# A change to a kernel

A Trainium2 kernel in Tile for eight cores. Each change is traced through the code before it is run; then its result is given, and at the end why.

## The inputs

From the reference program:

~~~python
kernel_name = 'mk_hybrid_d1_jaxref_r8_591ad9'
~~~

The reference program's inputs, by name, type and shape, before any split over the cores:

~~~text
L0_attn_a_hidden_states: bfloat16 [8, 512, 128]
L0_attn_a_ln_weight: bfloat16 [128]
L0_attn_a_ln_bias: bfloat16 [128]
L0_attn_a_k_weight: bfloat16 [512, 128]
L0_attn_a_q_weight: bfloat16 [512, 128]
L0_attn_a_bias: bfloat16 [128]
L0_attn_b_w_qkv: bfloat16 [384, 128]
L0_attn_b_w_out: bfloat16 [128, 128]
L0_ffn_gate_w: bfloat16 [128, 8]
L0_ffn_gate_b: bfloat16 [8]
L0_ffn_w1: bfloat16 [8, 128, 512]
L0_ffn_b1: bfloat16 [8, 512]
L0_ffn_w2: bfloat16 [8, 512, 128]
L0_ffn_b2: bfloat16 [8, 128]
L0_ffn_ws1: bfloat16 [128, 512]
L0_ffn_bs1: bfloat16 [512]
L0_ffn_ws2: bfloat16 [512, 128]
L0_ffn_bs2: bfloat16 [128]
~~~

## The kernel

This version passes the check below. Lines that stand in the diff are not repeated here, as marked.

~~~python
import contextlib
import math
import concourse.bass as bass
from concourse import mybir
F32 = mybir.dt.float32
F16 = mybir.dt.float16
BF16 = mybir.dt.bfloat16
U32 = mybir.dt.uint32
AF = mybir.ActivationFunctionType
OP = mybir.AluOpType
ET = mybir.EngineType
# ... lines 12 to 17 stand in the diff
    nc = tc.nc
    x_d = ins["L0_attn_a_hidden_states"]
    out_d = outs[0]
    with contextlib.ExitStack() as st:
# ... lines 22 to 28 stand in the diff
        st.enter_context(tc.manual_schedule(engines={ET.Activation, ET.PE, ET.SP}))
        def ctile(shape, dt, name):
            return cp.tile(shape, dt, name=name)
        def wtile(shape, dt, name):
            return wp.tile(shape, dt, name=name)
        x_nat = ctile([128, 4, 128], BF16, "x_nat")
        k_nat = ctile([128, 4, 128], BF16, "k_nat")
        q_sb = ctile([128, 4, 128], BF16, "q_sb")
        w1_sb = ctile([128, 9, 512], BF16, "w1_sb")
        w1b = ctile([128, 9, 512], BF16, "w1b")
        w1p = ctile([128, 9, 512], BF16, "w1p")
        w2_sb = ctile([128, 9, 4, 128], BF16, "w2_sb")
# ... lines 41 to 47 stand in the diff
        lnb = ctile([128, 128], BF16, "lnb")
# ... lines 49 to 56 stand in the diff
        ld(x_nat[:], x_d[:].rearrange("b (p n) h -> p (b n) h", n=4))
# ... lines 58 to 81 stand in the diff
        idh = ctile([128, 128], F16, "idh")
        idb = ctile([128, 128], BF16, "idb")
        iota8 = ctile([128, 8], F32, "iota8")
        bmask = ctile([128, 128], F32, "bmask")
# ... lines 86 to 92 stand in the diff
                                fill=0.0, base=0, pattern=[[-8, 16], [0, 8]], channel_multiplier=1)
        nc.gpsimd.affine_select(out=bm3, in_=bm3, compare_op=OP.is_ge, fill=0.0,
                                base=7, pattern=[[8, 16], [0, 8]], channel_multiplier=-1)
        def cbias(v, name):
            t = ctile([128, 1], F32, name)
            nc.vector.memset(t[:], v)
# ... lines 99 to 126 stand in the diff
            for i in range(n):
                nc.tensor.transpose(pt[:, i * 128:(i + 1) * 128], src[:, i, :], ident[:])
            o = wtile([128, n * 128], dt, tag)
            nc.vector.tensor_copy(o[:], pt[:])
# ... lines 131 to 443 stand in the diff
~~~

## The check

Each version is built for the chip and then run in the instruction-level simulator with its race detector on. The run must end, and the outputs must be finite and agree with the reference within bounds. A version can fail by a data race, a semaphore race, a deadlock, NaN or inf, wrong values, a read of memory that it has not written, or a refusal by the build. The simulator fills memory that was never written with NaN and refuses most reads of bytes that still belong to an earlier tile. Tile gives a tile its slot at its first write; tiles of one tag take their slots in the order in which the code first writes them, while other ready work may be reordered; a deadlock over slots is found when the kernel is built. The race detector takes semaphore waits and drains, with what follows from them, as order. Queue order serves between TensorE's matmuls and transposes, except in the row-tile case below; on another engine it does not order a compute instruction's write after an earlier compute instruction's read, whatever the distance. It also counts as data races, when nothing orders them, two engines on one PSUM bank and 32-partition quadrant, reads included; two matmuls from different row tiles of one tiling mode into one bank and quadrant; and two Pool instructions in which different Q7 cores both read or both write the same 16 partitions, the cores being counted from each operand's start partition. A wait on an engine's compute instruction covers its earlier compute instructions. Most reads of SBUF or PSUM bytes last written under another tensor's name are refused, padding included.

## Change 1, to the kernel above

~~~diff
--- before.py
+++ after.py
@@ -12,6 +12,8 @@
 PSUM = bass.MemoryType.PSUM
 EXPERTS = [8, 0, 1, 2, 3, 4, 5, 6, 7]
 QC = math.pi / 4 + 1e-6
+CH = [[0], [1, 2], [3]]
+NCH = len(CH)
 def input_shard_spec():
     return {"L0_attn_a_hidden_states": (("core_a", "core_b", "hbm"), None, None)}
 def kernel(tc, ins, outs):
@@ -22,7 +24,7 @@
         cp = st.enter_context(tc.tile_pool(name="const", bufs=1))
         wp = st.enter_context(tc.tile_pool(name="work", bufs=1))
         rp = st.enter_context(tc.tile_pool(name="rot", bufs=2))
-        hp = st.enter_context(tc.tile_pool(name="hrot", bufs=3))
+        hp = st.enter_context(tc.tile_pool(name="hrot", bufs=4))
         pmm = st.enter_context(tc.tile_pool(name="pmm", bufs=2, space=PSUM))
         py = st.enter_context(tc.tile_pool(name="py", bufs=2, space=PSUM))
         pmisc = st.enter_context(tc.tile_pool(name="pmisc", bufs=2, space=PSUM))
@@ -41,7 +43,7 @@
         b2_sb = ctile([9, 128], BF16, "b2_sb")
         gw_sb = ctile([128, 8], BF16, "gw_sb")
         gwb = ctile([128, 8], BF16, "gwb")
-        gwp = ctile([128, 8], F16, "gwp")
+        gwp = ctile([128, 8], BF16, "gwp")
         wqkv_nat = ctile([128, 3, 128], BF16, "wqkv_nat")
         wout_nat = ctile([128, 128], BF16, "wout_nat")
         lnw = ctile([128, 128], BF16, "lnw")
@@ -49,8 +51,6 @@
         ab = ctile([128, 128], BF16, "ab")
         ones32 = ctile([128, 128], F32, "ones32")
         nc.vector.memset(ones32[:], 1.0)
-        nc.gpsimd.memset(w1b[0:1, 8, :], 0.0)
-        nc.gpsimd.memset(gwb[0:1, :], 0.0)
         def row(d):
             return d.rearrange("(o h) -> o h", o=1)
         ld = nc.sync.dma_start
@@ -58,24 +58,25 @@
         nc.scalar.dma_start(k_nat[:], ins["L0_attn_a_k_weight"][:].rearrange("(p k) h -> p k h", k=4))
         ld(lnw[:], row(ins["L0_attn_a_ln_weight"][:]).broadcast_to([128, 128]))
         ld(lnb[:], row(ins["L0_attn_a_ln_bias"][:]).broadcast_to([128, 128]))
-        ld(gw_sb[1:128, :], ins["L0_ffn_gate_w"][1:128, :])
-        ld(gw_sb[0:1, :], row(ins["L0_ffn_gate_b"][:]))
-        ld(gwb[1:128, :], ins["L0_ffn_gate_w"][0:1, :].broadcast_to([127, 8]))
-        ld(w1_sb[1:128, 8, :], ins["L0_ffn_ws1"][1:128, :])
-        ld(w1_sb[0:1, 8, :], row(ins["L0_ffn_bs1"][:]))
-        ld(w1b[1:128, 8, :], ins["L0_ffn_ws1"][0:1, :].broadcast_to([127, 512]))
-        ld(q_sb[:], ins["L0_attn_a_q_weight"][:].rearrange("(p k) h -> p k h", k=4))
-        ld(ab[:], row(ins["L0_attn_a_bias"][:]).broadcast_to([128, 128]))
-        ld(w1_sb[0:1, 0:8, :], ins["L0_ffn_b1"][:].rearrange("(o e) h -> o e h", o=1))
+        ld(w1_sb[0:127, 8, :], ins["L0_ffn_ws1"][0:127, :])
+        ld(w1b[0:127, 8, :], ins["L0_ffn_ws1"][127:128, :].broadcast_to([127, 512]))
         for g in range(2):
             s = slice(4 * g, 4 * g + 4)
-            ld(w1_sb[1:128, s, :], ins["L0_ffn_w1"][s, 1:128, :].rearrange("e d h -> d e h"))
-            ld(w1b[1:128, s, :], ins["L0_ffn_w1"][s, 0, :].rearrange("(o e) h -> o e h", o=1).broadcast_to([127, 4, 512]))
+            ld(w1_sb[0:127, s, :], ins["L0_ffn_w1"][s, 0:127, :].rearrange("e d h -> d e h"))
+            ld(w1b[0:127, s, :], ins["L0_ffn_w1"][s, 127, :].rearrange("(o e) h -> o e h", o=1).broadcast_to([127, 4, 512]))
             if g == 0:
+                ld(q_sb[:], ins["L0_attn_a_q_weight"][:].rearrange("(p k) h -> p k h", k=4))
+                ld(ab[:], row(ins["L0_attn_a_bias"][:]).broadcast_to([128, 128]))
+                ld(w1p[127:128, 8, :], row(ins["L0_ffn_bs1"][:]))
+                ld(w1p[127:128, 0:8, :], ins["L0_ffn_b1"][:].rearrange("(o e) h -> o e h", o=1))
+                ld(gw_sb[0:127, :], ins["L0_ffn_gate_w"][0:127, :])
+                ld(gwb[0:127, :], ins["L0_ffn_gate_w"][127:128, :].broadcast_to([127, 8]))
+                ld(gwp[127:128, :], row(ins["L0_ffn_gate_b"][:]))
                 ld(w2_sb[:, 8], ins["L0_ffn_ws2"][:].rearrange("(k p) h -> p k h", p=128))
-                ld(b2_sb[0:8, :], ins["L0_ffn_b2"][:])
-                ld(b2_sb[8:9, :], row(ins["L0_ffn_bs2"][:]))
-            ld(w2_sb[:, s], ins["L0_ffn_w2"][s].rearrange("e (k p) h -> p e k h", p=128))
+        ld(w2_sb[:, 0:4], ins["L0_ffn_w2"][0:4].rearrange("e (k p) h -> p e k h", p=128))
+        ld(b2_sb[0:8, :], ins["L0_ffn_b2"][:])
+        ld(b2_sb[8:9, :], row(ins["L0_ffn_bs2"][:]))
+        ld(w2_sb[:, 4:8], ins["L0_ffn_w2"][4:8].rearrange("e (k p) h -> p e k h", p=128))
         ld(wqkv_nat[:], ins["L0_attn_b_w_qkv"][:].rearrange("(t p) d -> p t d", p=128))
         ld(wout_nat[:], ins["L0_attn_b_w_out"][:])
         id32 = ctile([128, 128], F32, "id32")
@@ -86,7 +87,7 @@
         nc.gpsimd.affine_select(out=id32[:], in_=ones32[:], compare_op=OP.is_equal, fill=0.0, base=0,
                                 pattern=[[-1, 128]], channel_multiplier=1)
         nc.vector.tensor_copy(idh[:], id32[:])
-        nc.gpsimd.memset(w1b[0:1, 0:8, :], 0.0)
+        nc.vector.tensor_copy(idb[:], id32[:])
         nc.gpsimd.iota(iota8[:], pattern=[[1, 8]], base=0, channel_multiplier=0, allow_small_or_imprecise_dtypes=True)
         bm3 = bmask[:].rearrange("p (h e) -> p h e", e=8)
         nc.gpsimd.affine_select(out=bm3, in_=ones32[:].rearrange("p (h e) -> p h e", e=8), compare_op=OP.is_ge,
@@ -99,28 +100,20 @@
             return t
         bias_rs = cbias(10.0 * math.log(2.0), "bias_rs")
         bias_e17 = cbias(1e-17, "bias_e17")
-        bias_q = cbias(QC, "bias_q")
         mhalf = ctile([128, 4], F32, "mhalf")
         nc.vector.memset(mhalf[:], -0.5)
-        H2 = [slice(0, 2), slice(2, 4)]
-        def rsqrt_ss(out, ss, floor, w, tag):
-            t = wtile([128, w], F32, tag + "t")
-            nc.vector.tensor_scalar(t[:], ss, floor, 2.0 ** 20, op0=OP.max, op1=OP.mult)
-            t2 = wtile([128, w], F32, tag + "u")
-            nc.scalar.activation(t2[:], t[:], AF.Ln)
-            nc.scalar.activation(out, t2[:], AF.Exp, bias=bias_rs[:], scale=-0.5)
-        def stats(src, tag):
-            stt = wtile([128, 2, 6], F32, tag + "st")
-            mv = wtile([128, 2, 2], F32, tag + "mv")
-            for n in range(2):
+        def stats(src, nt, tag):
+            stt = wtile([128, nt, 6], F32, tag + "st")
+            mv = wtile([128, nt, 2], F32, tag + "mv")
+            for n in range(nt):
                 nc.vector.bn_stats(stt[:, n, :], src[:, n, :])
                 nc.vector.bn_aggr(mv[:, n, :], stt[:, n, :])
             return mv
-        def rstd_pool(mv, tag):
-            v = wtile([128, 2], F32, tag + "ve")
+        def rstd_pool(mv, nt, tag):
+            v = wtile([128, nt], F32, tag + "ve")
             nc.vector.tensor_scalar(v[:], mv[:, :, 1], 1e-5, None, op0=OP.add)
-            r = wtile([128, 2], F32, tag + "rs")
-            nc.gpsimd.tensor_tensor(r[:], v[:], mhalf[:, 0:2], OP.pow)
+            r = wtile([128, nt], F32, tag + "rs")
+            nc.gpsimd.tensor_tensor(r[:], v[:], mhalf[:, 0:nt], OP.pow)
             return r
         def transposes(src, n, dt, ident, tag):
             pt = pmisc.tile([128, n * 128], dt, tag="misc", name=tag + "p")
@@ -131,313 +124,340 @@
             return o
         nc.scalar.preload_act_table_set("natural_log_exp_and_others")
         junk = rp.tile([128, 128], BF16, name="junk")
-        z = [None, None]
-        mv1 = [stats(x_nat[:, H2[h], :], f"l1{h}") for h in range(2)]
-        for h in range(2):
-            rl = wtile([128, 2], F32, f"l1rl{h}")
-            rs = wtile([128, 2], F32, f"l1rs{h}")
-            nc.scalar.activation(rl[:], mv1[h][:, :, 1], AF.Ln, bias=bias_e17[:])
-            nc.scalar.activation(rs[:], rl[:], AF.Exp, scale=-0.5)
-            xh = wtile([128, 2, 128], F16, f"xh{h}")
-            for n in range(2):
-                nc.vector.tensor_scalar(xh[:, n, :], x_nat[:, 2 * h + n, :], mv1[h][:, n, 0:1], rs[:, n:n + 1],
-                                        op0=OP.subtract, op1=OP.mult)
-            z[h] = wtile([128, 2, 128], F16, f"z{h}")
-            nc.vector.tensor_tensor(z[h][:], xh[:], lnw[:, None, :].broadcast_to([128, 2, 128]), OP.mult)
-            nc.vector.tensor_tensor(z[h][:], z[h][:], lnb[:, None, :].broadcast_to([128, 2, 128]), OP.add)
         kss = wtile([128, 4], F32, "kss")
-        for k in range(4):
-            nc.scalar.activation(junk[:], k_nat[:, k, :], AF.Square, accum_out=kss[:, k:k + 1])
+        rl = wtile([128, 4], F32, "rl")
+        rs0 = wtile([128, 4], F32, "rs0")
+        mv1 = [None] * 4
+        z = [None] * 4
+        zss = wtile([128, 4], F32, "zss")
+        zsm = wtile([128, 4], F32, "zsm")
+        zr = wtile([128, 4], F32, "zr")
+        for t in range(4):
+            mv1[t] = stats(x_nat[:, t:t + 1, :], 1, f"l1{t}")
+        for t in range(4):
+            nc.scalar.activation(rl[:, t:t + 1], mv1[t][:, 0, 1:2], AF.Ln, bias=bias_e17[:])
+            nc.scalar.activation(rs0[:, t:t + 1], rl[:, t:t + 1], AF.Exp, scale=-0.5)
+            nc.scalar.activation(junk[:], k_nat[:, t, :], AF.Square, accum_out=kss[:, t:t + 1])
+        krt = wtile([128, 4], F32, "krt")
+        nc.vector.tensor_scalar(krt[:], kss[:], 1e-24, 2.0 ** 20, op0=OP.max, op1=OP.mult)
         kr = wtile([128, 4], F32, "kr")
-        rsqrt_ss(kr[:], kss[:], 1e-24, 4, "kr")
+        nc.scalar.activation(krt[:], krt[:], AF.Ln)
+        nc.scalar.activation(kr[:], krt[:], AF.Exp, bias=bias_rs[:], scale=-0.5)
+        for t in range(4):
+            zt = wtile([128, 128], F16, f"zt{t}")
+            nc.vector.scalar_tensor_tensor(zt[:], x_nat[:, t, :], mv1[t][:, 0, 0:1], lnw[:], op0=OP.subtract, op1=OP.mult)
+            z[t] = wtile([128, 128], F16, f"z{t}")
+            nc.vector.scalar_tensor_tensor(z[t][:], zt[:], rs0[:, t:t + 1], lnb[:], op0=OP.mult, op1=OP.add)
+            zj = wtile([128, 128], BF16, f"zj{t}")
+            nc.vector.tensor_tensor_reduce(zj[:], z[t][:], z[t][:], 1.0, 0.0, OP.mult, OP.add, zss[:, t:t + 1])
+            nc.vector.tensor_scalar(zsm[:, t:t + 1], zss[:, t:t + 1], 1e-24, 2.0 ** 20, op0=OP.max, op1=OP.mult)
+            nc.scalar.activation(zsm[:, t:t + 1], zsm[:, t:t + 1], AF.Ln)
+            nc.scalar.activation(zr[:, t:t + 1], zsm[:, t:t + 1], AF.Exp, bias=bias_rs[:], scale=-0.5)
         kn = wtile([128, 4, 128], F16, "kn")
         for k in range(4):
             nc.vector.tensor_scalar(kn[:, k, :], k_nat[:, k, :], kr[:, k:k + 1], None, op0=OP.mult)
         kT = transposes(kn, 4, F16, idh, "kT")
-        qT = [None, None]
-        for h in range(2):
-            zss = wtile([128, 2], F32, f"zss{h}")
-            for n in range(2):
-                nc.scalar.activation(junk[:], z[h][:, n, :], AF.Square, accum_out=zss[:, n:n + 1])
-            zr = wtile([128, 2], F32, f"zr{h}")
-            rsqrt_ss(zr[:], zss[:], 1e-24, 2, f"zr{h}")
-            qn = wtile([128, 2, 128], F16, f"qn{h}")
-            for n in range(2):
-                nc.vector.tensor_scalar(qn[:, n, :], z[h][:, n, :], zr[:, n:n + 1], None, op0=OP.mult)
-            qT[h] = transposes(qn, 2, F16, idh, f"qT{h}")
         lds = []
-        for h in range(2):
-            ps = pmm.tile([128, 4, 256], F32, tag="mm1", name="ps")
+        for t in range(4):
+            qn = wtile([128, 1, 128], F16, f"qn{t}")
+            nc.vector.tensor_scalar(qn[:, 0, :], z[t][:], zr[:, t:t + 1], None, op0=OP.mult)
+            qT = transposes(qn, 1, F16, idh, f"qT{t}")
+            ps = pmm.tile([128, 4, 128], F32, tag="mm1", name="ps")
             for k in range(4):
-                nc.tensor.matmul(ps[:, k, :], lhsT=kT[:, k * 128:(k + 1) * 128], rhs=qT[h][:], start=True, stop=True)
-            s = rp.tile([128, 4, 256], F32, tag="s", name="s")
+                nc.tensor.matmul(ps[:, k, :], lhsT=kT[:, k * 128:(k + 1) * 128], rhs=qT[:], start=True, stop=True)
+            s = rp.tile([128, 4, 128], F32, tag="s", name="s")
             nc.vector.tensor_scalar(s[:], ps[:], 1.0 - 1e-6, -1.0 + 1e-6, op0=OP.min, op1=OP.max)
-            l1 = rp.tile([128, 4, 256], F16, tag="l1", name="l1")
-            l2 = rp.tile([128, 4, 256], F16, tag="l2", name="l2")
+            l1 = rp.tile([128, 4, 128], F16, tag="l1", name="l1")
+            l2 = rp.tile([128, 4, 128], F16, tag="l2", name="l2")
             nc.scalar.activation(l1[:], s[:], AF.Ln, bias=1.0, scale=1.0)
             nc.scalar.activation(l2[:], s[:], AF.Ln, bias=1.0, scale=-1.0)
-            ldt = rp.tile([128, 4, 256], F16, tag="ld", name="ld")
+            ldt = wtile([128, 4, 128], F16, f"ld{t}")
             nc.vector.tensor_tensor(ldt[:], l1[:], l2[:], OP.subtract)
             lds.append(ldt)
         nc.scalar.preload_act_table_set("sigmoid_and_others")
-        atans = []
-        for h in range(2):
-            t = rp.tile([128, 4, 256], F32, tag="t", name="t")
-            nc.scalar.activation(t[:], lds[h][:], AF.Tanh, scale=0.25)
-            a = rp.tile([128, 4, 256], F32, tag="a", name="a")
-            nc.scalar.activation(a[:], t[:], AF.Arctan)
-            atans.append(a)
+        atans = [wtile([128, 4, 128], F32, f"a{t}") for t in range(4)]
+        ths = [wtile([128, 4, 128], F32, f"th{t}") for t in range(4)]
+        def tanh(t):
+            nc.scalar.activation(ths[t][:], lds[t][:], AF.Tanh, scale=0.25)
+        def atan(t):
+            nc.scalar.activation(atans[t][:], ths[t][:], AF.Arctan)
+        tanh(0)
+        for t in range(1, 4):
+            tanh(t)
+            atan(t - 1)
+        atan(3)
         nc.scalar.preload_act_table_set("gelu_and_others")
-        nc.vector.tensor_tensor(gwp[:], gw_sb[:], gwb[:], OP.subtract)
-        for i, e in enumerate(EXPERTS):
-            eng = nc.vector if i in (0, 1, 3) else nc.gpsimd
-            eng.tensor_tensor(w1p[:, e, :], w1_sb[:, e, :], w1b[:, e, :], OP.subtract)
-        def attn_a_back(h):
-            a = atans[h]
-            y1 = rp.tile([128, 4, 256], F16, tag="y1", name="y1")
-            nc.vector.tensor_scalar(y1[:], a[:], QC, None, op0=OP.add)
-            y2 = rp.tile([128, 4, 256], F16, tag="y2", name="y2")
+        for e in EXPERTS:
+            nc.gpsimd.tensor_tensor(w1p[0:127, e, :], w1_sb[0:127, e, :], w1b[0:127, e, :], OP.subtract)
+        nc.vector.tensor_tensor(gwp[0:127, :], gw_sb[0:127, :], gwb[0:127, :], OP.subtract)
+        x1 = [wtile([128, len(c), 128], F32, f"x1_{i}") for i, c in enumerate(CH)]
+        x2 = [wtile([128, len(c), 128], F32, f"x2_{i}") for i, c in enumerate(CH)]
+        x3 = [wtile([128, len(c), 128], F32, f"x3_{i}") for i, c in enumerate(CH)]
+        mine = [wtile([128, len(c), 128], BF16, f"mine{i}") for i, c in enumerate(CH)]
+        xb = wtile([128, 4, 128], F32, "xb")
+        BT = [wtile([128, 4, 128], F16, f"BT{t}") for t in range(4)]
+        def ychain(t):
+            y1 = rp.tile([128, 4, 128], F16, tag="y1", name="y1")
+            nc.vector.tensor_scalar(y1[:], atans[t][:], QC, None, op0=OP.add)
+            y2 = rp.tile([128, 4, 128], F16, tag="y2", name="y2")
             nc.vector.tensor_tensor(y2[:], y1[:], y1[:], OP.mult)
             nc.vector.tensor_tensor(y2[:], y2[:], y2[:], OP.mult)
             nc.vector.tensor_tensor(y2[:], y2[:], y2[:], OP.mult)
-            BT = rp.tile([128, 4, 256], F16, tag="BT", name="BT")
-            nc.vector.tensor_tensor(BT[:], y2[:], y1[:], OP.mult)
-            yield
-            px = py.tile([128, 2, 128], F32, tag="y", name="px")
-            for n in range(2):
-                for k in range(4):
-                    nc.tensor.matmul(px[:, n, :], lhsT=BT[:, k, n * 128:(n + 1) * 128], rhs=q_sb[:, k, :],
-                                     start=(k == 0), stop=(k == 3))
-            yield
-            xss = wtile([128, 2], F32, f"xss{h}")
-            for n in range(2):
+            nc.vector.tensor_tensor(BT[t][:], y2[:], y1[:], OP.mult)
+        def mm_px(px, t):
+            for k in range(4):
+                nc.tensor.matmul(px, lhsT=BT[t][:, k, :], rhs=q_sb[:, k, :], start=(k == 0), stop=(k == 3))
+        def attn_a_back(c):
+            tiles = CH[c]
+            nt = len(tiles)
+            px = py.tile([128, nt, 128], F32, tag="y", name="px")
+            for n, t in enumerate(tiles):
+                mm_px(px[:, n, :], t)
+                yield
+            xss = wtile([128, nt], F32, f"xss{c}")
+            for n in range(nt):
                 nc.scalar.activation(junk[:], px[:, n, :], AF.Square, accum_out=xss[:, n:n + 1])
-            xsm = wtile([128, 2], F32, f"xsm{h}")
+            xsm = wtile([128, nt], F32, f"xsm{c}")
             nc.vector.tensor_scalar(xsm[:], xss[:], 1e-24 * (math.pi / 2) ** 18, None, op0=OP.max)
-            xr = wtile([128, 2], F32, f"xr{h}")
-            nc.gpsimd.tensor_tensor(xr[:], xsm[:], mhalf[:, 0:2], OP.pow)
-            x1 = wtile([128, 2, 128], F32, f"x1{h}")
-            for n in range(2):
-                nc.vector.scalar_tensor_tensor(x1[:, n, :], px[:, n, :], xr[:, n:n + 1], xb[:, 2 * h + n, :],
+            xr = wtile([128, nt], F32, f"xr{c}")
+            nc.gpsimd.tensor_tensor(xr[:], xsm[:], mhalf[:, 0:nt], OP.pow)
+            for n, t in enumerate(tiles):
+                nc.vector.scalar_tensor_tensor(x1[c][:, n, :], px[:, n, :], xr[:, n:n + 1], xb[:, t, :],
                                                op0=OP.mult, op1=OP.add)
-            res["x1", h] = x1
-            yield
-        xb = wtile([128, 4, 128], F32, "xb")
-        nc.vector.tensor_tensor(xb[:], x_nat[:], ab[:, None, :].broadcast_to([128, 4, 128]), OP.add)
+            yield
+        xn = [wtile([128, len(c), 128], BF16, f"xnf{i}") for i, c in enumerate(CH)]
+        comb = [wtile([128, len(c), 16], F16, f"comb{i}") for i, c in enumerate(CH)]
+        for i in range(NCH):
+            nc.vector.memset(xn[i][:, :, 127:128], 1.0)
+            nc.vector.memset(comb[i][:], 0.0)
+            nc.vector.memset(comb[i][:, :, 8:9], 1.0)
         res = {}
-        xn = [wtile([128, 2, 128], F16, f"xnf{h}") for h in range(2)]
-        comb = [wtile([128, 2, 16], F16, f"comb{h}") for h in range(2)]
-        for h in range(2):
-            nc.vector.memset(xn[h][:, :, 0:1], 1.0)
-            nc.vector.memset(comb[h][:], 0.0)
-            nc.vector.memset(comb[h][:, :, 8:9], 1.0)
-        def ffn_pre(xin, h, tag):
-            mv = stats(xin, tag)
-            rs = rstd_pool(mv, tag)
-            for n in range(2):
-                nc.vector.tensor_scalar(xn[h][:, n, 1:128], xin[:, n, 1:128], mv[:, n, 0:1], rs[:, n:n + 1],
+        def ffn_pre(xin, c, tag, slack=0):
+            nt = len(CH[c])
+            mv = stats(xin, nt, tag)
+            rs = rstd_pool(mv, nt, tag)
+            for n in range(nt):
+                nc.vector.tensor_scalar(xn[c][:, n, 0:127], xin[:, n, 0:127], mv[:, n, 0:1], rs[:, n:n + 1],
                                         op0=OP.subtract, op1=OP.mult)
-            yield
-            xT = transposes(xn[h], 2, F16, idh, tag + "xT")
-            yield
-            pl = pmisc.tile([128, 2, 8], F32, tag="misc", name="pl")
-            for n in range(2):
+            for _ in range(slack):
+                yield
+            xT = transposes(xn[c], nt, BF16, idb, tag + "xT")
+            res[tag] = dict(xT=xT)
+            yield
+            pl = pmisc.tile([128, nt, 8], F32, tag="misc", name="pl")
+            for n in range(nt):
                 nc.tensor.matmul(pl[:, n, :], lhsT=xT[:, n * 128:(n + 1) * 128], rhs=gwp[:], start=True, stop=True)
-            m8 = wtile([128, 2, 8], F32, tag + "m8")
-            i8 = wtile([128, 2, 8], U32, tag + "i8")
-            for n in range(2):
+            m8 = wtile([128, nt, 8], F32, tag + "m8")
+            i8 = wtile([128, nt, 8], U32, tag + "i8")
+            for n in range(nt):
                 nc.vector.max(m8[:, n, :], pl[:, n, :])
-            for n in range(2):
+            for n in range(nt):
                 nc.vector.max_index(i8[:, n, :], m8[:, n, :], pl[:, n, :])
-            d = wtile([128, 2], F32, tag + "d")
+            d = wtile([128, nt], F32, tag + "d")
             nc.vector.tensor_tensor(d[:], m8[:, :, 0], m8[:, :, 1], OP.subtract)
-            i8f = wtile([128, 2, 2], F32, tag + "i8f")
+            i8f = wtile([128, nt, 2], F32, tag + "i8f")
             nc.vector.tensor_copy(i8f[:], i8[:, :, 0:2])
-            eq = wtile([128, 2, 2, 8], F32, tag + "eq")
+            eq = wtile([128, 2, nt, 8], F32, tag + "eq")
             for j in range(2):
-                nc.vector.tensor_tensor(eq[:, j], iota8[:, None, :].broadcast_to([128, 2, 8]),
-                                        i8f[:, :, j:j + 1].broadcast_to([128, 2, 8]), OP.is_equal)
-            res[tag] = dict(xT=xT, d=d, eq=eq)
-            yield
-        def ffn_gate(h, tag):
+                nc.vector.tensor_tensor(eq[:, j], iota8[:, None, :].broadcast_to([128, nt, 8]),
+                                        i8f[:, :, j:j + 1].broadcast_to([128, nt, 8]), OP.is_equal)
+            res[tag].update(d=d, eq=eq)
+            yield
+        def ffn_gate(c, tag):
+            nt = len(CH[c])
             r = res[tag]
-            th = wtile([128, 2], F32, tag + "th")
+            th = wtile([128, nt], F32, tag + "th")
             nc.scalar.activation(th[:], r["d"][:], AF.Tanh, scale=0.5)
-            g = wtile([128, 2, 2], F32, tag + "g")
-            cm = wtile([128, 2, 8], F32, tag + "cm")
+            g = wtile([128, 2, nt], F32, tag + "g")
+            cm = wtile([128, nt, 8], F32, tag + "cm")
             nc.vector.tensor_scalar(g[:, 0], th[:], 0.5, 0.5, op0=OP.mult, op1=OP.add)
             nc.vector.tensor_scalar(g[:, 1], th[:], -0.5, 0.5, op0=OP.mult, op1=OP.add)
             eq = r["eq"]
-            nc.vector.tensor_tensor(eq[:], eq[:], g[:, :, :, None].broadcast_to([128, 2, 2, 8]), OP.mult)
+            nc.vector.tensor_tensor(eq[:], eq[:], g[:, :, :, None].broadcast_to([128, 2, nt, 8]), OP.mult)
             nc.vector.tensor_tensor(cm[:], eq[:, 0], eq[:, 1], OP.add)
-            nc.vector.tensor_copy(comb[h][:, :, 0:8], cm[:])
+            nc.vector.tensor_copy(comb[c][:, :, 0:8], cm[:])
             r["cm"] = cm
-        def ffn_bias(h, tag, acc):
-            pc = pmisc.tile([16, 256], F16, tag="misc", name="pc")
-            for m in range(2):
-                nc.tensor.transpose(pc[:, m * 128:(m + 1) * 128], comb[h][:, m, :], idh[:])
-            cT = wtile([16, 256], F16, tag + "cT")
+        def ffn_bias(c, tag, acc):
+            nt = len(CH[c])
+            pc = pmisc.tile([16, nt * 128], F16, tag="misc", name="pc")
+            for m in range(nt):
+                nc.tensor.transpose(pc[:, m * 128:(m + 1) * 128], comb[c][:, m, :], idh[:])
+            cT = wtile([16, nt * 128], F16, tag + "cT")
             nc.vector.tensor_copy(cT[:], pc[:])
-            pb = pmisc.tile([128, 2, 128], F32, tag="misc", name="pb")
-            for n in range(2):
+            pb = pmisc.tile([128, nt, 128], F32, tag="misc", name="pb")
+            for n in range(nt):
                 nc.tensor.matmul(pb[:, n, :], lhsT=cT[0:9, n * 128:(n + 1) * 128], rhs=b2_sb[:], start=True, stop=True)
             nc.vector.tensor_tensor(acc[:], pb[:], acc[:], OP.add)
-        def ffn(xin, h, tag, bg, dst):
-            r = res[tag]
-            xT = r["xT"]
-            acc = wtile([128, 2, 128], F32, tag + "acc")
+        def ffn(xins, pre, accs, dsts, bgs, on_done=None):
+            units = [(c, i) for c in range(NCH) for i in range(9)]
             hTs = {}
-            def mm1(i):
+            def mm1(u):
+                c, i = units[u]
+                w = 128 * len(CH[c])
+                xT = res[pre + str(c)]["xT"]
+                ph = pmm.tile([128, 4, w], F32, tag="mm1", name="ph")
+                for k in range(4):
+                    nc.tensor.matmul(ph[:, k, :], lhsT=w1p[:, EXPERTS[i], k * 128:(k + 1) * 128], rhs=xT[:],
+                                     start=True, stop=True)
+                hT = hp.tile([128, 4, w], BF16, tag="hT", name="hT")
+                nc.scalar.activation(hT[:], ph[:], AF.Gelu)
+                hTs[u] = hT
+            def mm2(u):
+                c, i = units[u]
+                nt = len(CH[c])
                 e = EXPERTS[i]
-                ph = pmm.tile([128, 4, 256], F32, tag="mm1", name="ph")
-                for k in range(4):
-                    nc.tensor.matmul(ph[:, k, :], lhsT=w1p[:, e, k * 128:(k + 1) * 128], rhs=xT[:], start=True, stop=True)
-                hT = hp.tile([128, 4, 256], BF16, tag="hT", name="hT")
-                nc.scalar.activation(hT[:], ph[:], AF.Gelu)
-                hTs[i] = hT
-            def mm2(i):
-                e = EXPERTS[i]
-                hT = hTs.pop(i)
-                yp = py.tile([128, 2, 128], F32, tag="y", name="yp")
-                for n in range(2):
+                hT = hTs.pop(u)
+                yp = py.tile([128, nt, 128], F32, tag="y", name="yp")
+                for n in range(nt):
                     for k in range(4):
                         nc.tensor.matmul(yp[:, n, :], lhsT=hT[:, k, n * 128:(n + 1) * 128], rhs=w2_sb[:, e, k, :],
                                          start=(k == 0), stop=(k == 3))
                 if i == 0:
-                    nc.vector.tensor_tensor(acc[:], yp[:], xin[:], OP.add)
+                    nc.vector.tensor_tensor(accs[c][:], yp[:], xins[c][:], OP.add)
                     return
-                o = dst if (i == 8 and dst is not None) else acc
-                for n in range(2):
-                    nc.vector.scalar_tensor_tensor(o[:, n, :], yp[:, n, :], r["cm"][:, n, e:e + 1], acc[:, n, :],
-                                                   op0=OP.mult, op1=OP.add)
-            mm1(0)
-            for i in range(1, 9):
-                mm1(i)
-                if i == 1:
-                    ffn_gate(h, tag)
-                mm2(i - 1)
-                if i == 3:
-                    ffn_bias(h, tag, acc)
-                next(bg, None)
-            mm2(8)
-            for _ in bg:
+                o = dsts[c] if i == 8 else accs[c]
+                for n in range(nt):
+                    nc.vector.scalar_tensor_tensor(o[:, n, :], yp[:, n, :], res[pre + str(c)]["cm"][:, n, e:e + 1],
+                                                   accs[c][:, n, :], op0=OP.mult, op1=OP.add)
+                if i == 8 and on_done:
+                    on_done(c)
+            bgs = [[s, g] for s, g in bgs]
+            N = len(units)
+            for u in range(N + 2):
+                if u < N:
+                    mm1(u)
+                    if units[u][1] == 1:
+                        ffn_gate(units[u][0], pre + str(units[u][0]))
+                if u >= 2:
+                    mm2(u - 2)
+                    c, i = units[u - 2]
+                    if i == 2:
+                        ffn_bias(c, pre + str(c), accs[c])
+                for b in bgs:
+                    if u >= b[0]:
+                        next(b[1], None)
+            for b in bgs:
+                for _ in b[1]:
+                    pass
+        def run(g):
+            for _ in g:
                 pass
-            return acc
-        def chain(*gens):
-            for g in gens:
-                yield from g
-        nc.vector.tensor_copy(idb[:], id32[:])
-        for _ in attn_a_back(0):
-            pass
-        for _ in ffn_pre(res["x1", 0], 0, "f10"):
-            pass
+        ychain(0)
+        nc.vector.tensor_tensor(xb[:], x_nat[:], ab[:, None, :].broadcast_to([128, 4, 128]), OP.add)
+        back = [attn_a_back(c) for c in range(NCH)]
+        next(back[0])
+        next(back[0])
+        ychain(1)
+        pre0 = ffn_pre(x1[0], 0, "f10")
+        next(pre0)
+        run(pre0)
+        ychain(2)
+        ychain(3)
         def bg_b():
-            yield from attn_a_back(1)
-            yield from ffn_pre(res["x1", 1], 1, "f11")
-        x2 = [None, None]
-        x2[0] = ffn(res["x1", 0], 0, "f10", bg_b(), None)
-        wqkvT = [None]
-        woutT = [None]
-        pre = {}
-        vx = [wtile([128, 2, 136], BF16, f"vx{h}") for h in range(2)]
-        for h in range(2):
-            nc.vector.memset(vx[h][:, :, 128:136], 1.0)
-        def qkv(h, evac):
-            mv = stats(x2[h], f"l3{h}")
-            rs = rstd_pool(mv, f"l3{h}")
-            xn3 = wtile([128, 2, 128], F16, f"xn3{h}")
-            for n in range(2):
-                nc.vector.tensor_scalar(xn3[:, n, :], x2[h][:, n, :], mv[:, n, 0:1], rs[:, n:n + 1],
+            yield from back[1]
+            yield from ffn_pre(x1[1], 1, "f11", slack=2)
+        def bg_c():
+            yield from back[2]
+            yield from ffn_pre(x1[2], 2, "f12", slack=2)
+        wT = {}
+        vx = wtile([128, 4, 256], BF16, "vx")
+        nc.vector.memset(vx[:, :, 128:256], 1.0)
+        kpre = wtile([128, 3, 128], BF16, "kpre")
+        qpre = wtile([128, 384], BF16, "qpre")
+        pre_c = {}
+        def qkv(c, evac, slack=0):
+            t0 = CH[c][0]
+            nt = len(CH[c])
+            mv = stats(x2[c], nt, f"l3{c}")
+            rs = rstd_pool(mv, nt, f"l3{c}")
+            xn3 = wtile([128, nt, 128], BF16, f"xn3{c}")
+            for n in range(nt):
+                nc.vector.tensor_scalar(xn3[:, n, :], x2[c][:, n, :], mv[:, n, 0:1], rs[:, n:n + 1],
                                         op0=OP.subtract, op1=OP.mult)
-            yield
-            x3T = transposes(xn3, 2, F16, idh, f"x3T{h}")
-            yield
-            pq = pmisc.tile([128, 256], F32, tag="misc", name="pq")
-            nc.tensor.matmul(pq[:], lhsT=wqkvT[0][:, 0:128], rhs=x3T[:], start=True, stop=True)
-            pkv = pmisc.tile([128, 2, 256], F32, tag="misc", name="pkv")
-            for n in range(2):
-                nc.tensor.matmul(pkv[:, n, :], lhsT=x3T[:, n * 128:(n + 1) * 128], rhs=wqkvT[0][:, 128:384],
+            for _ in range(slack):
+                yield
+            x3T = transposes(xn3, nt, BF16, idb, f"x3T{c}")
+            yield
+            pkv = pmisc.tile([128, nt, 256], F32, tag="misc", name="pkv")
+            for n in range(nt):
+                nc.tensor.matmul(pkv[:, n, :], lhsT=x3T[:, n * 128:(n + 1) * 128], rhs=wT["qkv"][:, 128:384],
                                  start=True, stop=True)
-            nc.vector.tensor_copy(vx[h][:, :, 0:128], pkv[:, :, 128:256])
-            kp, qp = pkv[:, :, 0:128], pq[:]
+            pq = pmisc.tile([128, nt * 128], F32, tag="misc", name="pq")
+            nc.tensor.matmul(pq[:], lhsT=wT["qkv"][:, 0:128], rhs=x3T[:], start=True, stop=True)
+            pre_c[c] = (pkv[:, :, 0:128], pq[:])
             if evac:
-                ks = wtile([128, 2, 128], BF16, f"kpre{h}")
-                nc.vector.tensor_copy(ks[:], kp)
-                qs = wtile([128, 256], BF16, f"qpre{h}")
-                nc.vector.tensor_copy(qs[:], qp)
-                kp, qp = ks[:], qs[:]
-            pre[h] = (kp, qp)
-            yield
-        def bg_c():
-            wqkvT[0] = transposes(wqkv_nat, 3, BF16, idb, "wqkvT")
-            yield
-            woutT[0] = transposes(wout_nat[:].rearrange("p (o h) -> p o h", o=1), 1, BF16, idb, "woutT")
-            yield
-            yield from qkv(0, True)
-        x2[1] = ffn(res["x1", 1], 1, "f11", bg_c(), None)
+                nc.vector.tensor_copy(kpre[:, t0:t0 + nt, :], pkv[:, :, 0:128])
+                nc.vector.tensor_copy(qpre[:, t0 * 128:(t0 + nt) * 128], pq[:])
+            nc.vector.tensor_copy(vx[:, t0:t0 + nt, 0:128], pkv[:, :, 128:256])
+            yield
+        def bg_w():
+            wT["qkv"] = transposes(wqkv_nat, 3, BF16, idb, "wqkvT")
+            yield
+            wT["out"] = transposes(wout_nat[:].rearrange("p (o h) -> p o h", o=1), 1, BF16, idb, "woutT")
+            yield
+        ffn(x1, "f1", x2, x2, [(0, bg_b()), (9, bg_c()), (7, bg_w()), (11, qkv(0, True, 2)), (20, qkv(1, True, 4))])
         nc.scalar.preload_act_table_set("natural_log_exp_and_others")
-        kf, qf = [None, None], [None, None]
-        def fmap(src, shape, name):
+        kf = wtile([128, 4, 128], BF16, "kf")
+        qf = wtile([128, 512], BF16, "qf")
+        def fmap(src, out, shape, name):
             e = wtile(shape, BF16, name + "e")
             nc.scalar.activation(e[:], src, AF.Exp)
             nc.vector.tensor_scalar(e[:], e[:], 1.0, None, op0=OP.min)
-            f = wtile(shape, BF16, name)
-            nc.vector.scalar_tensor_tensor(f[:], src, 0.0, e[:], op0=OP.max, op1=OP.add)
-            return f
-        kf[0] = fmap(pre[0][0], [128, 2, 128], "kf0")
-        qf[0] = fmap(pre[0][1], [128, 256], "qf0")
-        for _ in qkv(1, False):
-            pass
-        kf[1] = fmap(pre[1][0], [128, 2, 128], "kf1")
-        pk = py.tile([128, 136], F32, tag="y", name="pk")
-        for h in range(2):
-            for n in range(2):
-                nc.tensor.matmul(pk[:], lhsT=kf[h][:, n, :], rhs=vx[h][:, n, :], start=(h + n == 0), stop=(h + n == 2))
-        qf[1] = fmap(pre[1][1], [128, 256], "qf1")
-        ksum = wtile([128, 1], F32, "ksum")
-        nc.vector.tensor_copy(ksum[:], pk[:, 128:129])
-        ksm = wtile([128, 128], BF16, "ksm")
-        nc.vector.tensor_scalar(ksm[:], bmask[:], ksum[:], None, op0=OP.mult)
-        kvm = wtile([128, 128], BF16, "kvm")
-        nc.vector.tensor_tensor(kvm[:], pk[:, 0:128], bmask[:], OP.mult)
-        rN = [None, None]
-        pO = [None, None]
-        for h in range(2):
+            nc.vector.scalar_tensor_tensor(out, src, 0.0, e[:], op0=OP.max, op1=OP.add)
+        fmap(kpre[:], kf[:, 0:3, :], [128, 3, 128], "k012")
+        q3 = qkv(2, False)
+        run(q3)
+        fmap(qpre[:], qf[:, 0:384], [128, 384], "q012")
+        fmap(pre_c[2][0], kf[:, 3:4, :], [128, 1, 128], "k3")
+        pk = py.tile([128, 2, 128], F32, tag="y", name="pk")
+        for t in range(4):
+            nc.tensor.matmul(pk[:], lhsT=kf[:, t, :], rhs=vx[:, t, :], start=(t == 0), stop=(t == 3))
+        fmap(pre_c[2][1], qf[:, 384:512], [128, 128], "q3")
+        kvm = wtile([128, 2, 128], BF16, "kvm")
+        nc.vector.tensor_tensor(kvm[:], pk[:], bmask[:, None, :].broadcast_to([128, 2, 128]), OP.mult)
+        norm = {}
+        for lo, hi in ((0, 128), (128, 512)):
+            w = hi - lo
             pn = pmm.tile([128, 2, 512], F32, tag="mm1", name="pn")
-            nc.tensor.matmul(pn[:, 0, 0:256], lhsT=ksm[:], rhs=qf[h][:], start=True, stop=True)
-            nc.tensor.matmul(pn[:, 1, 0:256], lhsT=kvm[:], rhs=qf[h][:], start=True, stop=True)
-            r = wtile([128, 256], F32, f"rN{h}")
-            nc.vector.tensor_scalar(r[:], pn[:, 0, 0:256], 1e-6, None, op0=OP.max)
+            nc.tensor.matmul(pn[:, 1, 0:w], lhsT=kvm[:, 1, :], rhs=qf[:, lo:hi], start=True, stop=True)
+            nc.tensor.matmul(pn[:, 0, 0:w], lhsT=kvm[:, 0, :], rhs=qf[:, lo:hi], start=True, stop=True)
+            r = wtile([128, w], F32, f"rN{lo}")
+            nc.vector.tensor_scalar(r[:], pn[:, 1, 0:w], 1e-6, None, op0=OP.max)
             nc.scalar.activation(r[:], r[:], AF.Ln)
             nc.scalar.activation(r[:], r[:], AF.Exp, scale=-1.0)
-            rN[h], pO[h] = r, pn
+            oT = wtile([128, w], BF16, f"oT{lo}")
+            nc.vector.tensor_tensor(oT[:], pn[:, 0, 0:w], r[:], OP.mult)
+            for j in range(w // 128):
+                norm[lo // 128 + j] = oT[:, j * 128:(j + 1) * 128]
         nc.scalar.preload_act_table_set("gelu_and_others")
-        def attn_out(h):
-            oT = wtile([128, 256], BF16, f"oT{h}")
-            nc.vector.tensor_tensor(oT[:], pO[h][:, 1, 0:256], rN[h][:], OP.mult)
-            pz = py.tile([128, 2, 128], F32, tag="y", name="pz")
-            for n in range(2):
-                nc.tensor.matmul(pz[:, n, :], lhsT=oT[:, n * 128:(n + 1) * 128], rhs=woutT[0][:], start=True, stop=True)
-            x3 = wtile([128, 2, 128], F32, f"x3{h}")
-            nc.vector.tensor_tensor(x3[:], pz[:], x2[h][:], OP.add)
-            res["x3", h] = x3
+        def attn_out(c):
+            nt = len(CH[c])
+            pz = py.tile([128, nt, 128], F32, tag="y", name="pz")
+            for n, t in enumerate(CH[c]):
+                nc.tensor.matmul(pz[:, n, :], lhsT=norm[t], rhs=wT["out"][:], start=True, stop=True)
+            nc.vector.tensor_tensor(x3[c][:], pz[:], x2[c][:], OP.add)
         attn_out(0)
-        for _ in ffn_pre(res["x3", 0], 0, "f20"):
-            pass
-        attn_out(1)
-        mine = [wtile([128, 2, 128], BF16, f"mine{h}") for h in range(2)]
-        every = [wtile([128, 8, 256], BF16, f"every{h}") for h in range(2)]
+        run(ffn_pre(x3[0], 0, "f20"))
+        def bg_d():
+            attn_out(1)
+            yield
+            yield from ffn_pre(x3[1], 1, "f21", slack=2)
+        def bg_e():
+            attn_out(2)
+            yield
+            yield from ffn_pre(x3[2], 2, "f22", slack=2)
+        every = [wtile([128, 8, len(c) * 128], BF16, f"every{i}") for i, c in enumerate(CH)]
         grp = [list(range(8))]
-        ffn(res["x3", 0], 0, "f20", ffn_pre(res["x3", 1], 1, "f21"), mine[0])
-        with tc.collective(replica_groups=grp, shared_outs=[every[0][:], every[1][:]], sems=2) as cc:
-            def send(h):
-                cc.remote_dma_broadcast_einops(every[h][:], mine[h][:].rearrange("p n h -> p (n h)"),
-                                               remote_sem=cc.sems[h], repeat="R p f -> S p R f")
-            send(0)
-            cc.wait_inc(cc.sems[0], 16, acquire=[every[0][:]])
-            od = out_d[:].rearrange("r (p n) h -> p r n h", n=4)
-            nc.sync.dma_start(od[:, :, 0:2, :], every[0][:].rearrange("p r (n h) -> p r n h", n=2))
-            ffn(res["x3", 1], 1, "f21", iter(()), mine[1])
-            send(1)
-            cc.wait_inc(cc.sems[1], 16, acquire=[every[1][:]])
-            nc.sync.dma_start(od[:, :, 2:4, :], every[1][:].rearrange("p r (n h) -> p r n h", n=2))
+        od = out_d[:].rearrange("r (p n) h -> p r n h", n=4)
+        with tc.collective(replica_groups=grp, shared_outs=[e[:] for e in every], sems=NCH) as cc:
+            def send(c):
+                cc.remote_dma_broadcast_einops(every[c][:], mine[c][:].rearrange("p n h -> p (n h)"),
+                                               remote_sem=cc.sems[c], repeat="R p f -> S p R f")
+            def finish(c):
+                cc.wait_inc(cc.sems[c], 16, acquire=[every[c][:]])
+                nc.sync.dma_start(od[:, :, CH[c][0]:CH[c][-1] + 1, :],
+                                  every[c][:].rearrange("p r (n h) -> p r n h", h=128))
+            def done(c):
+                send(c)
+                finish(c)
+            ffn(x3, "f2", x3, mine, [(0, bg_d()), (5, bg_e())], on_done=done)
~~~

### Trace

1. Hunks in order.
 - `CH = [[0], [1, 2], [3]]`, `NCH` = 3: the four token tiles become three chunks.
 - `hrot` goes from 3 to 4 bufs (tag hT). `gwp` becomes BF16.
 - Two Pool memsets of row 0 go. The loads now fill rows 0:127, the bias goes straight into row 127 of `w1p` and `gwp`, and w2/b2 are reordered.
 - `idb` is made early. The `w1b` memset and `bias_q` go.
 - `stats` and `rstd_pool` take `nt`. Attention A runs per tile, with `tensor_tensor_reduce`.
 - PSUM tags mm1, y, misc get new shapes.
 - `ffn` runs 27 units with mm2 two units behind, and background generators.
 - `pk` becomes [128,2,128], `vx` 256 wide, and the norm is split at 128.
 - The whole second FFN sits in the collective, with 3 semaphores.

2. Bias row. Who writes `w1p` row 127? `ld(w1p[127:128, 8, :], ...)` and `ld(w1p[127:128, 0:8, :], ...)` cover all nine experts. Rows 0:127 come from `nc.gpsimd.tensor_tensor(w1p[0:127, e, :], ...)` with sources loaded on rows 0:127. Row 127 of `w1_sb`, `w1b`, `gw_sb` and `gwb` is unwritten but never read now. Normalised x sums to zero, so subtracting weight row 127 absorbs column 127, and `memset(xn[i][:, :, 127:128], 1.0)` multiplies the bias. Compute operands start at partition 0; only DMAs start at 127. The removed memsets have no remaining reader.

3. Dtypes. The gate now multiplies BF16 `xT` by BF16 `gwp`, where both were F16. Matmuls accumulate FP32 into PSUM. The coarser logits can flip a top-2 choice near a tie; the printed lines give no bound, so this stays a numerical risk. The BF16 transposes use `idb` and a BF16 `pt`; `idb` is written by `tensor_copy(idb[:], id32[:])` before any use.

4. Front end. `zt` = (x − mean)·lnw, then `z` = zt·rs0 + lnb: the same LayerNorm in another order. `zss` is an F32 accumulator of z·z; floor, 2^20 scale, Ln and Exp with `bias_rs` match the removed `rsqrt_ss`. `ps` [128,4,128] F32 is 2048 bytes, one bank; its four matmuls are complete groups in disjoint columns. By the Trainium skill's PSUM page, a start clears bits and not data, so finished columns survive. `ldt`, `ths` and `atans` have a tile per t, so no slot pressure.

5. PSUM space. mm1 maximum: `ph` [128,4,256] and `pn` [128,2,512], 4096 bytes, 2 banks × 2 bufs = 4. y: at most 1024 bytes, 2 banks. misc: `pkv` at 2048 bytes, 2 banks. The sum is 8 banks, as available. `pn[:, 1, 0:384]` takes 1536 bytes of one bank.

6. Can tag y deadlock in FFN 1? u=0: bg_b writes `px` for tile 1. u=1: tile 2. u=2: mm2(0) takes the other slot, then `px` is evacuated. bg_c: `px` at u=9, mm2(8) at u=10 takes the other slot, then `px` is read. Never three live. hT: at trip u the live ones are u, u−1, u−2, three of four slots. mm1 is freed by the Gelu of the same trip.

7. Are generator results ready in program order? bg_b: u0 and u1 matmuls, u2 evacuation, u3 and u4 slack, u5 `res["f11"]` with xT, u6 d and eq. Chunk 1's mm1 is u=9, its gate u=10. bg_c: u9, u10 back, u11 and u12 slack, u13 xT, u14 gate inputs; needed at u=18 and 19. bg_w sets `wT["qkv"]` at u=7; qkv(0) starts at u=11, after x2[0] ends in mm2(8) at u=10, and uses the weights at u=14. qkv(1) starts at u=20, after mm2(17) at u=19, and uses them at u=25; the last trip is u=28, where mm2(26) finishes x2[2]. Nothing reads early.

8. misc tag: `qkv(2, False)` leaves `pkv` and `pq` in both slots. The next misc tile is in `ffn_pre(x3[0], ...)`, after both `fmap` calls read them. `fmap` itself and `pk` use no misc slot. Closed.

9. `nc.tensor.matmul(pk[:], lhsT=kf[:, t, :], rhs=vx[:, t, :], ...)`: the output is [128,2,128] and rhs [128,256]. Does that match? Both hold 256 elements per partition, in one bank of the tile, under 512 columns. The printed lines show no refusal over rank; element counts agree. `vx` columns 128:256 are ones, so `pk[:,1,:]` is the key sum in every column; masked by `bmask` it equals the old `ksm`. `kpre[:, 0:3]` and `qpre[:, 0:384]` are filled by chunks 0 and 1 and `kf[:, 3:4]`, `qf[:, 384:512]` by chunk 2, so every byte is written.

10. Norm: lo=0 fills `norm[0]`; lo=128, w=384 fills 1, 2, 3. Two `pn` tiles fit the two mm1 slots. `pn[:, 1]` and `pn[:, 0]` lie in separate banks.

11. FFN 2: `x3` serves as input and accumulator. At i==0, `accs[c]` = yp + `xins[c]` is an exact-overlap elementwise add, and `ffn_pre` has read x3 earlier. bg_d: u0 pz, u1 and u2 slack, u3 xT, u4 gate; bg_e the same at u5 to u9. Needed at u=9 and 18. `pz` at u0 is read at once by the x3 add.

12. Gate shapes: eq [128,2,nt,8] with g [128,2,nt] broadcast on the last axis, `eq[:, j]` [128,nt,8]: consistent for nt=1 and 2. `comb` is rewritten in columns 0:8 only; column 8 keeps 1.

13. Collective: done(0) at u=10, done(1) at u=19, done(2) at u=28. Each chunk has its own `every`, `mine` and `cc.sems[c]`, waited once for 16, so no increment can serve another wait. Every core sends before it waits, as written in `done`. A blocked output wait holds no producer of `mine[0]`: its DMA is on `nc.sync`, and the producers are on other engines. The `od` slices 0:1, 1:3, 3:4 cover n=4 without overlap. Pool `pow` work for bg_d and bg_e now lies inside the collective but precedes done(0) in program order.

14. Names: tiles with one buffer carry distinct names (`zt0`, `l10st`, `l30ve`, `f10xT`, `k012e`, `oT128`), so none is recycled while alive. SBUF: the larger additions are `ths` and `atans` at 8 KiB each, against four 9 KiB weight buffers; far from the limit.

15. No certain fault emerges. The riskiest new access is the `w1p` row 127, closed by the two DMA loads into `w1p[127:128, ...]`. Left over are gate rounding in BF16 and the rank difference at `pk`. The forecast is a pass.

Verdict before the run: it passes the check (chance of passing: 77 in 100).

### Result

The version passed the check.

## Why change 1 passed

A near version read memory that it had not written, or went out of bounds:

~~~text
concourse.bass_interp.WorkerFailure: Worker process crashed during simulation: 1 (exit code 1), 2 (exit code 1), 3 (exit code 1), 4 (exit code 1), 5 (exit code 1), 6 (exit code 1), 7 (exit code 1), 8 (exit code 1)
Worker 1 raised RuntimeError: Attempt to read data for sbuf tensor xb_381 (id: 106) accessed memory that's uninitialized
(The other workers' errors are in this exception's `raised`, and on stderr.)
~~~

From that version to this one:

~~~diff
--- before.py
+++ after.py
@@ -344,8 +344,8 @@
                 pass
         ychain(0)
+        nc.vector.tensor_tensor(xb[:], x_nat[:], ab[:, None, :].broadcast_to([128, 4, 128]), OP.add)
         back = [attn_a_back(c) for c in range(NCH)]
         next(back[0])
         next(back[0])
-        nc.vector.tensor_tensor(xb[:], x_nat[:], ab[:, None, :].broadcast_to([128, 4, 128]), OP.add)
         ychain(1)
         pre0 = ffn_pre(x1[0], 0, "f10")
~~~

The two versions differ only in where they write `xb`, the residual sum that `attn_a_back` reads. Creating `back` runs nothing. With `CH[0] = [0]`, the first `next(back[0])` issues the four `px` matmuls and yields. The second runs on to `nc.vector.scalar_tensor_tensor(x1[c][:, n, :], px[:, n, :], xr[:, n:n + 1], xb[:, t, :],`, which reads `xb[:, 0, :]`. In this version `nc.vector.tensor_tensor(xb[:], x_nat[:], ...)` comes after `ychain(0)`, before both calls, and writes all four tiles of `xb`. Tile therefore records a write followed by a read.

The near version has the same line after the two calls, so the code reads `xb` before writing it. Its run stopped with "sbuf tensor xb_381 ... accessed memory that's uninitialized". The message names the tensor, not the instruction. The reader is this one: the kernel's lines all stand above or in the diff, and no other line reads `xb`.

The rule comes from the code and the message: program order fixes which write a read follows, and Tile does not make a read wait for a write that the code issues after it. In the kernel before the change the `xb` add also stood ahead of every run of the generators. What the chip would return for the unwritten bytes was not run.

The trace in hindsight. The forecast was right, but no step tests `xb`, the near miss. Step 7 hand-runs the generators inside `ffn`, not the two `next(back[0])` calls before it.

Step 15 calls the `w1p` row 127 "the riskiest new access". That is a judgement, and the two loads do close that row; but it passes over `xb`, read in the second `next(back[0])`, where the near version failed.

Step 14 is false: "the larger additions are `ths` and `atans` at 8 KiB each". They replace the rotating `t` and `a` tiles, 2 × 4096 bytes each, also 8 KiB, so they add nothing.

The recounted trips, banks and slots hold. The pass settles the step 3 gate rounding on the tested inputs, and the step 9 rank difference at `pk` for build and simulator.

To carry over. When a change drives generators by hand with `next`, list the buffers each resumption reads and check that each is written earlier in program order.
